# A change to a kernel

A Trainium2 kernel in Tile. Each change is traced through the code before it is run; then its result is given, and at the end why.

## The inputs

The reference program's inputs, by name, type and shape:

~~~text
x: float32 [2, 2048, 512]
ctx_1024: float32 [2, 128, 512]
mask_BxSxS2_ik1: int32 [2, 2048, 128]
L0_xattn_Wq: float32 [512, 1024]
L0_xattn_bq: float32 [1024]
L0_xattn_Wk: float32 [512, 1024]
L0_xattn_bk: float32 [1024]
L0_xattn_Wv: float32 [512, 1024]
L0_xattn_bv: float32 [1024]
L0_xattn_Wo: float32 [1024, 512]
L0_xattn_bo: float32 [512]
L0_xattn_gamma: float32 [512]
L0_xattn_beta: float32 [512]
L1_xattn_Wq: float32 [512, 512]
L1_xattn_Wk: float32 [512, 512]
L1_xattn_Wv: float32 [512, 512]
L1_xattn_Wo: float32 [512, 512]
L1_xattn_bo: float32 [512]
L1_xattn_ln_gamma: float32 [512]
L1_xattn_ln_beta: float32 [512]
~~~

## The kernel

This version passes the check below.

~~~python
import math
from contextlib import ExitStack
import concourse.bass as bass
import concourse.tile as tile
from concourse import mybir
from concourse.masks import make_identity
from concourse._compat import with_exitstack
F32 = mybir.dt.float32
AF = mybir.ActivationFunctionType
ALU = mybir.AluOpType
AX = mybir.AxisListType
PSUM = bass.MemoryType.PSUM
DRAM = bass.MemoryType.DRAM
P = 128
TB = 512
NQ = TB // P
EPS_LN = 1e-5
EPS_SM = 1e-15
@with_exitstack
def two_cross_attentions(
    ctx: ExitStack,
    tc: tile.TileContext,
    x: bass.AP,
    xT: bass.AP,
    cT: bass.AP,
    maskT: bass.AP,
    wq0: bass.AP,
    bq0: bass.AP,
    wk0: bass.AP,
    bk0: bass.AP,
    wv0: bass.AP,
    bv0: bass.AP,
    wo0: bass.AP,
    bo0: bass.AP,
    g0: bass.AP,
    b0: bass.AP,
    g0c: bass.AP,
    b0c: bass.AP,
    wq1: bass.AP,
    wq1n: bass.AP,
    wk1: bass.AP,
    wv1: bass.AP,
    wo1: bass.AP,
    bo1: bass.AP,
    g1: bass.AP,
    b1: bass.AP,
    out: bass.AP,
):
    nc = tc.nc
    B, S, D = x.shape
    K = maskT.shape[1]
    E = wv0.shape[1]
    H = 16
    DK = E // H
    HD = D // H
    assert K == P and DK == 64 and HD == 32
    ND = D // P
    NE = E // P
    NG = H // 4
    SPB = S // TB
    NB = B * SPB
    scaling = 1.0 / math.sqrt(HD)
    def where(t):
        return t // SPB, (t % SPB) * TB
    E_ = mybir.EngineType
    ctx.enter_context(
        tc.manual_schedule(engines={E_.PE, E_.Activation, E_.DVE, E_.Pool, E_.SP})
    )
    const = ctx.enter_context(tc.tile_pool(name="const", bufs=1))
    xs = ctx.enter_context(tc.tile_pool(name="xs", bufs=4))
    dram = ctx.enter_context(tc.tile_pool(name="dram", bufs=1, space=DRAM))
    p_sc = ctx.enter_context(tc.tile_pool(name="p_sc", bufs=1, space=PSUM))
    p_mm = ctx.enter_context(tc.tile_pool(name="p_mm", bufs=2, space=PSUM))
    p_av = ctx.enter_context(tc.tile_pool(name="p_av", bufs=2, space=PSUM))
    def sc_tiles(name, shape):
        return [p_sc.tile([P, *shape], F32, tag=f"sc{n}", name=f"{name}_{n}") for n in range(2)]
    def mm_tile(name):
        return p_mm.tile([P, TB], F32, tag="mm", name=name)
    def av_tile(name):
        return p_av.tile([P, TB], F32, tag="av", name=name)
    ident = const.tile([P, P], F32, tag="ident", name="ident")
    make_identity(nc, ident)
    mhalf = const.tile([P, 1], F32, tag="mhalf", name="mhalf")
    nc.vector.memset(mhalf, -0.5)
    ones = const.tile([P, 32], F32, tag="ones", name="ones")
    nc.vector.memset(ones, 1.0)
    idle = mm_tile("idle")
    for _ in range(6):
        nc.tensor.matmul(idle[:, :P], ident, ident, start=True, stop=True)
    one_row = const.tile([4, P], F32, tag="one_row", name="one_row")
    nc.vector.memset(one_row, 1.0)
    sel = const.tile([P, NG, K], F32, tag="sel", name="sel")
    for g in range(NG):
        for r in range(4):
            rows = slice(32 * r, 32 * (r + 1))
            nc.vector.tensor_scalar(
                sel[rows, g, :], ident[rows, 32 * r + g : 32 * r + g + 1].to_broadcast([32, K]),
                -1.0, None, ALU.mult,
            )
    rel = const.tile([P, 1], F32, tag="rel", name="rel")
    ncs = const.tile([P, NB * NE], F32, tag="ncs", name="ncs")
    k1 = const.tile([P, NG, B * K], F32, tag="k1", name="k1")
    v1 = const.tile([P, B, D], F32, tag="v1", name="v1")
    wide = const.tile([P, 2 * ND, TB], F32, tag="wide", name="wq0")
    wq0s = wide.rearrange("p c m -> p (c m)").rearrange("p (n c m) -> p n c m", n=NG, c=ND)
    def chunks(w):
        return w.rearrange("(c p) m -> p c m", p=P)
    def columns(pool, v, name, queue=nc.sync):
        sb = pool.tile(list(v.shape), F32, tag=name, name=name)
        queue.dma_start(sb, v)
        return sb
    def row(pool, v, name, tag=None):
        sb = pool.tile([P, v.shape[1]], F32, tag=tag or name, name=name)
        nc.sync.dma_start(sb, v.partition_broadcast(P).rearrange("p o m -> p (o m)"))
        return sb
    u_dram = {
        (t, g): dram.tile([P, 2 * TB], F32, tag=f"u_{t}_{g}", name=f"u_{t}_{g}")
        for t in range(NB)
        for g in range(NG)
    }
    top_dram = {
        (t, g): dram.tile([P, 2], F32, tag=f"top_{t}_{g}", name=f"top_{t}_{g}")
        for t in range(NB)
        for g in range(NG)
    }
    rows_dram = [dram.tile([2 * NG, 4, TB], F32, tag=f"rows_{t}", name=f"rows_{t}") for t in range(NB)]
    halves = [range(0, NB // 2), range(NB // 2, NB)]
    den_dram = [
        dram.tile([len(h) * H, TB], F32, tag=f"den_{n}", name=f"den_{n}") for n, h in enumerate(halves)
    ]
    r_dram = [
        dram.tile([len(h) * H, TB], F32, tag=f"r_{n}", name=f"r_{n}") for n, h in enumerate(halves)
    ]
    def den_rows(of, t, g):
        r0 = (t % (NB // 2)) * H + 4 * g
        return of[t // (NB // 2)][r0 : r0 + 4, :]
    fours = ctx.enter_context(tc.tile_pool(name="fours", bufs=4))
    big = ctx.enter_context(tc.tile_pool(name="big", bufs=4))
    eight = ctx.enter_context(tc.tile_pool(name="eight", bufs=8))
    four = ctx.enter_context(tc.tile_pool(name="four", bufs=4))
    uTs, rs, zs, ys, open0 = {}, {}, {}, {}, {}
    def fetch_u(t, g):
        u = big.tile([P, 2, TB], F32, tag="big", name=f"uT_{t}_{g}")
        nc.sync.dma_start(u.rearrange("p j q -> p (j q)"), u_dram[t, g])
        uTs[t, g] = u
    def fetch_r(t, g):
        r = four.tile([P, TB], F32, tag="q", name=f"r_{t}_{g}")
        nc.sync.dma_start(r, den_rows(r_dram, t, g).unsqueeze(1).to_broadcast([4, 32, TB]))
        rs[t, g] = r
    def normalise(t, g):
        u, r = uTs[t, g], rs.pop((t, g))
        nc.gpsimd.tensor_tensor(u, u, r.unsqueeze(1).to_broadcast([P, 2, TB]), ALU.mult)
    def load_residual(t, i):
        b, q0 = where(t)
        z = eight.tile([P, D], F32, tag="z", name=f"z_{t}_{i}")
        nc.sync.dma_start(z, x[b, q0 + i * P : q0 + (i + 1) * P, :])
        zs[t, i] = z
    def residual(t, i):
        nc.gpsimd.tensor_tensor(zs[t, i], zs[t, i], bo0s, ALU.add)
    all_sums = {}
    def sums0(n, pool, tag, bufs):
        all_sums[n] = pool.tile([P, TB], F32, tag=tag, bufs=bufs, name=f"sums0_{n}")
        nc.sync.dma_start(all_sums[n][n * P // 2 : (n + 1) * P // 2, :], den_dram[n])
    def reciprocals0(n):
        rows = slice(n * P // 2, (n + 1) * P // 2)
        sums = all_sums[n][rows, :]
        nc.vector.tensor_scalar(sums, sums, rel[rows, :], None, ALU.add)
        nc.vector.reciprocal(sums, sums)
        nc.sync.dma_start(r_dram[n], sums)
    with tc.tile_pool(name="w1", bufs=1) as w1, tc.tile_pool(name="a2", bufs=2) as a2, tc.tile_pool(
        name="a3", bufs=3
    ) as a3, tc.tile_pool(name="a4", bufs=4) as a4:
        cTs = w1.tile([P, ND, B * K], F32, tag="cT", name="cT")
        first = w1.tile([P, 2 * ND, TB], F32, tag="first", name="wk0")
        wk0s = first.rearrange("p c m -> p (c m)").rearrange("p (n c m) -> p n c m", n=NG, c=ND)
        for c in (slice(0, 2), slice(2, 4)):
            nc.scalar.dma_start(cTs[:, c, :], cT[:, c, :])
            nc.sync.dma_start(wk0s[:, 0, c, :], wk0[:, 0, c, :])
        bk0s = columns(w1, bk0, "bk0", nc.scalar)
        bq0s = columns(w1, bq0, "bq0", nc.scalar)
        def load_x(t):
            b, q0 = where(t)
            pool, tag = (big, "big") if t // 2 % 2 else (xs, "xt")
            tiles = []
            for h in range(2):
                xt = pool.tile([P, 2, TB], F32, tag=tag, name=f"xt_{t}_{h}")
                nc.sync.dma_start(xt, xT[b, q0 // TB, h])
                tiles.append(xt)
            xts[t] = tiles
        def load_mask(t):
            b, q0 = where(t)
            m = a4.tile([P, TB], F32, tag="mask", name=f"mask_{t}")
            nc.gpsimd.dma_start(m, maskT[b, :, q0 : q0 + TB])
            return m
        xts = {}
        load_x(0)
        nc.sync.dma_start(wq0s[:, 0], wq0[:, 0])
        bo1s = row(eight, bo1, "bo1", "z")
        b0s = row(const, b0, "b0")
        nc.gpsimd.tensor_tensor(b0s, b0s, bo1s, ALU.add)
        masks = {0: load_mask(0), 1: load_mask(1)}
        load_x(1)
        wv0s = []
        for c in range(ND):
            w = big.tile([P, 2, TB], F32, tag="big", name=f"wv0_{c}")
            wv0s.append(w.rearrange("p n q -> p (n q)"))
            nc.sync.dma_start(wv0s[c], wv0[c * P : (c + 1) * P, :])
        bv0s = [row(eight, bv0[:, n * TB : (n + 1) * TB], f"bv0_{n}", "z") for n in range(E // TB)]
        for n in range(1, NG):
            nc.sync.dma_start(wk0s[:, n], wk0[:, n])
            nc.sync.dma_start(wq0s[:, n], wq0[:, n])
        k0 = w1.tile([P, NE, B * K], F32, tag="k0", name="k0")
        v0 = w1.tile([P, B, E], F32, tag="v0", name="v0")
        def keys0(e):
            ps = mm_tile(f"psk0_{e}")
            for c in range(ND):
                nc.tensor.matmul(
                    ps[:, : B * K], wk0s[:, e // 2, c, (e % 2) * P : (e % 2 + 1) * P], cTs[:, c, :],
                    start=(c == 0), stop=(c == ND - 1),
                )
            nc.scalar.activation(
                k0[:, e, :], ps[:, : B * K], AF.Identity, bias=bk0s[:, e : e + 1]
            )
        def values0(b, n):
            ps = mm_tile(f"psv0_{b}_{n}")
            at = slice(n * TB, (n + 1) * TB)
            for c in range(ND):
                nc.tensor.matmul(
                    ps, cTs[:, c, b * K : (b + 1) * K], wv0s[c][:, at],
                    start=(c == 0), stop=(c == ND - 1),
                )
            nc.vector.tensor_tensor(v0[:, b, at], ps, bv0s[n], ALU.add)
        s1 = w1.tile([P, NG, 2, P], F32, tag="s1", name="s1")
        s2 = w1.tile([P, NG, 2, P], F32, tag="s2", name="s2")
        s4 = w1.tile([P, NG, 2, P], F32, tag="s4", name="s4")
        db0 = w1.tile([P, NE], F32, tag="db0", name="db0")
        def halves0(g):
            return [
                [wq0s[:, g, 2 * k : 2 * k + 2, m * P : (m + 1) * P] for k in range(2)]
                for m in range(2)
            ]
        def weight_sums(g):
            (a11, a12), (a21, a22) = halves0(g)
            nc.vector.tensor_tensor(s1[:, g], a21, a22, ALU.add)
            nc.vector.tensor_tensor(a21, a11, a21, ALU.subtract)
            nc.vector.tensor_tensor(s2[:, g], s1[:, g], a11, ALU.subtract)
            nc.vector.tensor_tensor(s4[:, g], a12, s2[:, g], ALU.subtract)
        token_sums = {}
        def sums_tile(p, n, c):
            return eight.tile([P, TB], F32, tag="z", name=f"t{n}_{p}_{c}")
        def token_sums_1(p):
            (b11, _), (b12, b22) = xts[2 * p], xts[2 * p + 1]
            for c in range(2):
                t1, t2 = sums_tile(p, 1, c), sums_tile(p, 2, c)
                nc.vector.tensor_tensor(t1, b12[:, c], b11[:, c], ALU.subtract)
                nc.vector.tensor_tensor(t2, b22[:, c], t1, ALU.subtract)
                token_sums[p, c] = t1, t2
        def token_sums_2(p):
            (_, b21), (b12, b22) = xts[2 * p], xts[2 * p + 1]
            for c in range(2):
                t1, t2 = token_sums[p, c]
                nc.vector.tensor_tensor(b12[:, c], b22[:, c], b12[:, c], ALU.subtract)
                t4 = sums_tile(p, 4, c)
                nc.vector.tensor_tensor(t4, b21[:, c], t2, ALU.subtract)
                token_sums[p, c] = t1, t2, t4
        queries = {}
        def queries0(t, e):
            ps = mm_tile(f"psq0_{t}_{e}")
            for c in range(ND):
                nc.tensor.matmul(
                    ps, wq0s[:, e // 2, c, (e % 2) * P : (e % 2 + 1) * P], xts[t][c // 2][:, c % 2, :],
                    start=(c == 0), stop=(c == ND - 1),
                )
            q = four.tile([P, TB], F32, tag="q", name=f"q0_{t}_{e}")
            nc.scalar.activation(q, ps, AF.Identity, bias=bq0s[:, e : e + 1])
            queries[t, e] = q
        def queries_pair(p, g, before):
            a, b = 2 * p, 2 * p + 1
            e0, e1 = 2 * g, 2 * g + 1
            (a11, a12), (a21, a22) = halves0(g)
            (b11, b21), (b12, b22) = xts[a], xts[b]
            t1, t2, t4 = zip(*(token_sums[p, c] for c in range(2)))
            def product(n, w, x, tile_of):
                ps = tile_of(f"ps{n}_{p}_{g}")
                for c in range(2):
                    nc.tensor.matmul(
                        ps, w[:, c, :], x[c] if isinstance(x, tuple) else x[:, c, :],
                        start=(c == 0), stop=(c == 1),
                    )
                return ps
            def q_tile(t, e):
                queries[t, e] = four.tile([P, TB], F32, tag="q", name=f"q0_{t}_{e}")
                return queries[t, e]
            def add(out, ps, sb, bias=None):
                if bias is None:
                    nc.vector.tensor_tensor(out, ps, sb, ALU.add)
                else:
                    nc.vector.scalar_tensor_tensor(
                        out=out, in0=ps, scalar=bias, in1=sb, op0=ALU.add, op1=ALU.add
                    )
            less1 = db0[:, e0 : e0 + 1]
            c11 = q_tile(a, e0)
            ps = product(1, a11, b11, mm_tile)
            nc.scalar.activation(c11, ps, AF.Identity, bias=bq0s[:, e1 : e1 + 1])
            exponentials0(*before[0])
            c12 = q_tile(b, e0)
            add(c12, product(6, s2[:, g], t2, mm_tile), c11)
            c21 = q_tile(a, e1)
            add(c21, product(7, a21, b12, av_tile), c12)
            add(c11, product(2, a12, b21, av_tile), c11, less1)
            exponentials0(*before[1])
            c22 = q_tile(b, e1)
            ps = product(5, s1[:, g], t1, mm_tile)
            add(c22, ps, c21)
            add(c12, ps, c12, less1)
            add(c21, product(4, a22, t4, mm_tile), c21)
            add(c12, product(3, s4[:, g], b22, av_tile), c12)
        tops0, probs0 = {}, {}
        last4 = w1.tile([P, 4], F32, tag="last4", name="last4")
        order = [(2 * p + n, g) for p in range(NB // 2) for g in range(NG) for n in range(2)]
        def scores0(t, g):
            b, _ = where(t)
            st = sc_tiles(f"st_{t}_{g}", [2, TB])
            for n in range(2):
                q = queries.pop((t, 2 * g + n))
                for j in range(2):
                    rows = slice(j * DK, (j + 1) * DK)
                    nc.tensor.matmul(
                        st[n][:, j, :], k0[rows, 2 * g + n, b * K : (b + 1) * K], q[rows, :],
                        start=True, stop=True,
                    )
            pair = fours.tile([P, 2, 2, TB], F32, tag="p1", name=f"sm_{t}_{g}")
            n0 = 2 * (order.index((t, g)) - len(order) + 2)
            if n0 >= 0:
                top = last4[:, n0 : n0 + 2]
            else:
                top = a2.tile([P, 2], F32, tag="top", name=f"top_{t}_{g}")
            for n in range(2):
                sm = pair[:, n]
                nc.vector.tensor_tensor_reduce(
                    out=sm, in0=st[n], in1=masks[t].unsqueeze(1).to_broadcast([P, 2, TB]),
                    scale=1.0, scalar=-3.4028234e38, op0=ALU.mult, op1=ALU.max,
                    accum_out=top[:, n : n + 1],
                )
                probs0[t, 2 * g + n] = sm
            if n0 >= 0:
                return
            nc.sync.dma_start(top_dram[t, g], top)
            every = a2.tile([P, 2 * P], F32, tag="every", name=f"every_{t}_{g}")
            flat = top_dram[t, g].rearrange("p n -> (p n)").unsqueeze(0)
            nc.sync.dma_start(every, flat.to_broadcast([P, 2 * P]))
            tops0[t, g] = every
        def exponentials0(t, g):
            i = t * NE + 2 * g
            if (t, g) in tops0:
                top = a2.tile([P, 2], F32, tag="whole", name=f"whole_{t}_{g}")
                every = tops0.pop((t, g)).rearrange("p (q n) -> p n q", n=2)
                nc.vector.tensor_reduce(top, every, AX.X, ALU.max)
                nc.vector.tensor_scalar_mul(ncs[:, i : i + 2], top, -1.0)
            for n in range(2):
                s = probs0[t, 2 * g + n]
                nc.scalar.activation(s, s, AF.Exp, bias=ncs[:, i + n : i + n + 1])
                nc.gpsimd.tensor_tensor(
                    s, s, masks[t].unsqueeze(1).to_broadcast([P, 2, TB]), ALU.mult
                )
        def attend0(t, g):
            b, _ = where(t)
            p = [probs0[t, 2 * g + j // 2][:, j % 2, :] for j in range(4)]
            ps = av_tile(f"den0_{t}_{g}")
            for j in range(4):
                nc.tensor.matmul(ps[32 * j : 32 * (j + 1), :], ones, p[j], start=True, stop=True)
            den = a4.tile([P, TB], F32, tag="den", name=f"dens0_{t}_{g}")
            nc.scalar.copy(den, ps)
            u = a3.tile([P, 2, TB], F32, tag="u", name=f"u0_{t}_{g}")
            for half in range(2):
                ps = av_tile(f"psu0_{t}_{g}_{half}")
                for j in range(4):
                    d = (4 * g + j) * DK + half * 32
                    nc.tensor.matmul(
                        ps[32 * j : 32 * (j + 1), :], v0[:, b, d : d + 32], p[j],
                        start=True, stop=True,
                    )
                nc.scalar.copy(u[:, half, :], ps)
            nc.sync.dma_start(
                den_rows(den_dram, t, g), den.rearrange("(j n) q -> j n q", n=32)[:, 0, :]
            )
            nc.sync.dma_start(u_dram[t, g], u.rearrange("p j q -> p (j q)"))
        bo0s, g0s = row(const, bo0, "bo0"), row(const, g0, "g0")
        g1s, b1s = row(const, g1, "g1"), row(const, b1, "b1")
        b0cs = columns(const, b0c, "b0c")
        g0cs = columns(const, g0c, "g0c")
        wo0s = []
        def load_wo0():
            for n in range(NE // 2):
                w = xs.tile([P, 2, TB], F32, tag="xt", name=f"wo0_{n}")
                nc.sync.dma_start(w, chunks(wo0)[:, 2 * n : 2 * n + 2, :])
                wo0s.append(w)
        nc.vector.tensor_tensor(db0[:, :-1], bq0s[:, :-1], bq0s[:, 1:], ALU.subtract)
        for i in range(len(order) // 2):
            p, g = i // NG, i % NG
            steps0 = order[2 * i : 2 * i + 2]
            if g == (2 if p == 0 else 1) and p + 1 < NB // 2:
                for t in (2 * p + 2, 2 * p + 3):
                    load_x(t)
                    masks[t] = load_mask(t)
            if p == 0:
                for e in (2 * g, 2 * g + 1):
                    keys0(e)
            if i == 1:
                for n in range(E // TB):
                    values0(1, n)
            if i == 4:
                w = w1.tile([P, 2 * ND, TB], F32, tag="first", name="wkv1")
                wk1s, wv1s = w[:, :ND, :], w[:, ND:, :]
                nc.sync.dma_start(wk1s, chunks(wk1))
                nc.sync.dma_start(wv1s, chunks(wv1))
            if i == 12:
                sums0(0, w1, "sums0", 1)
            if i == 13:
                load_wo0()
            if i == 0:
                queries0(0, 0)
                queries0(0, 1)
            else:
                queries_pair(p, g, order[2 * i - 2 : 2 * i])
            if i == len(order) // 2 - 1:
                for n in range(NG):
                    fetch_u(0, n)
            scores0(*steps0[0])
            if i == 0:
                queries0(1, 0)
                queries0(1, 1)
                weight_sums(1)
            else:
                attend0(*order[2 * i - 2])
            if i == 0:
                token_sums_1(0)
            elif g == NG - 1 and p + 1 < NB // 2:
                token_sums_1(p + 1)
            scores0(*steps0[1])
            if i == 0:
                for n in range(E // TB):
                    values0(0, n)
                token_sums_2(0)
                weight_sums(2)
            elif i < len(order) // 2 - 1:
                attend0(*order[2 * i - 1])
            if g == NG - 1 and p + 1 < NB // 2:
                token_sums_2(p + 1)
            if i in (1, 2):
                weight_sums((3, 0)[i - 1])
        wq1s, wo1s = wide[:, :ND, :], wide[:, ND:, :]
        def values1(b):
            ps = mm_tile(f"psv1_{b}")
            for c in range(ND):
                nc.tensor.matmul(
                    ps, cTs[:, c, b * K : (b + 1) * K], wv1s[:, c, :],
                    start=(c == 0), stop=(c == ND - 1),
                )
            nc.scalar.copy(v1[:, b, :], ps)
        def keys1(g):
            ps = mm_tile(f"psk1_{g}")
            for c in range(ND):
                nc.tensor.matmul(
                    ps[:, : B * K], wk1s[:, c, g * P : (g + 1) * P], cTs[:, c, :],
                    start=(c == 0), stop=(c == ND - 1),
                )
            nc.scalar.copy(k1[:, g, :], ps[:, : B * K])
        two_ncs = w1.tile([P, NB * NE, 2], F32, tag="two_ncs", name="two_ncs")
        nM = w1.tile([P, 1], F32, tag="nM", name="nM")
        for i in range(NQ):
            load_residual(0, i)
        attend0(*order[-3])
        residual(0, 0)
        tr = av_tile("trtop")
        nc.tensor.transpose(tr[:4, :P], last4, ident)
        last = w1.tile([4, 1], F32, tag="last", name="last")
        nc.vector.tensor_reduce(last, tr[:4, :P], AX.X, ALU.max)
        diag = w1.tile([4, 4], F32, tag="diag", name="diag")
        nc.vector.tensor_scalar(diag, ident[:4, :4], last, -1.0, ALU.mult, ALU.mult)
        keys1(0)
        ps = av_tile("whole")
        nc.tensor.matmul(ps[:, :4], one_row, diag, start=True, stop=True)
        for n in range(2):
            t, g = order[n - 2]
            at = t * NE + 2 * g
            nc.vector.tensor_copy(ncs[:, at : at + 2], ps[:, 2 * n : 2 * n + 2])
        nc.vector.tensor_copy(two_ncs, ncs.unsqueeze(2).to_broadcast([P, NB * NE, 2]))
        nc.vector.tensor_reduce(nM, ncs, AX.X, ALU.min)
        exponentials0(*order[-2])
        keys1(1)
        trc = av_tile("trc")
        nc.tensor.transpose(trc[:, :P], two_ncs.rearrange("p i j -> p (i j)"), ident)
        nc.vector.tensor_scalar(rel, trc[:, 0:1], nM, 80.0, ALU.subtract, ALU.min)
        nc.scalar.activation(rel, rel, AF.Exp)
        nc.vector.tensor_scalar_mul(rel, rel, EPS_SM)
        keys1(2)
        exponentials0(*order[-1])
        reciprocals0(0)
        for g in range(NG):
            fetch_r(0, g)
            normalise(0, g)
        keys1(3)
        nc.sync.dma_start(wq1s, chunks(wq1))
        residual(0, 1)
        values1(0)
        attend0(*order[-2])
        values1(1)
        attend0(*order[-1])
        residual(0, 2)
        residual(0, 3)
    two = ctx.enter_context(tc.tile_pool(name="two", bufs=2))
    three = ctx.enter_context(tc.tile_pool(name="three", bufs=3))
    one = ctx.enter_context(tc.tile_pool(name="one", bufs=1))
    late = ctx.enter_context(tc.tile_pool(name="late", bufs=12))
    small = ctx.enter_context(tc.tile_pool(name="small", bufs=8))
    def statistics(z, name, scaled=True):
        bn = small.tile([P, 6], F32, tag="bn", name=f"bn{name}")
        nc.vector.bn_stats(bn, z)
        mv = small.tile([P, 2], F32, tag="mv", name=f"mv{name}")
        nc.vector.bn_aggr(mv, bn)
        rstd = small.tile([P, 1], F32, tag="rstd", name=f"rstd{name}")
        nc.vector.tensor_scalar_add(rstd, mv[:, 1:2], EPS_LN)
        nc.gpsimd.tensor_tensor(rstd, rstd, mhalf, ALU.pow)
        if not scaled:
            return rstd, mv[:, 0:1]
        shift = small.tile([P, 1], F32, tag="shift", name=f"shift{name}")
        nc.vector.tensor_scalar_mul(shift, mv[:, 0:1], -1.0)
        nc.gpsimd.tensor_tensor(shift, shift, rstd, ALU.mult)
        return rstd, shift
    def project0(t, i, half):
        if half == 0:
            open0[t, i] = (av_tile if t == 0 and i < 2 else mm_tile)(f"pso0_{t}_{i}")
        ps = open0[t, i]
        for n in range(4 * half, 4 * half + 4):
            nc.tensor.matmul(
                ps, uTs[t, n // 2][:, n % 2, i * P : (i + 1) * P], wo0s[n // 2][:, n % 2, :],
                start=(n == 0), stop=(n == NE - 1),
            )
    def rest0(t, i):
        z = zs[t, i]
        nc.vector.tensor_tensor(z, open0.pop((t, i)), z, ALU.add)
    def moments0(t, i):
        z = zs[t, i]
        zs[t, i] = z, statistics(z, f"0_{t}_{i}")
    def norm0(t, i):
        z, (rstd, shift) = zs[t, i]
        nc.scalar.activation(z, z, AF.Identity, bias=shift, scale=rstd)
        y = late.tile([P, D], F32, tag="y", name=f"y_{t}_{i}")
        nc.gpsimd.tensor_tensor(y, z, g0s, ALU.mult)
        nc.gpsimd.tensor_tensor(y, y, b0s, ALU.add)
        zs[t, i], ys[t, i] = z, y
    yTs, q1s = {}, {}
    def turn(t, half):
        if half == 0:
            yTs[t] = one.tile([P, ND, TB], F32, tag="yT", name=f"yT_{t}")
        rows = range(2 * half, 2 * half + 2)
        at = slice(rows[0] * P, (rows[-1] + 1) * P)
        for c in range(ND):
            tr = (mm_tile if c % 2 else av_tile)(f"tr_{t}_{c}_{half}")
            for i in rows:
                z = zs[t, i]
                nc.tensor.transpose(tr[:, i * P : (i + 1) * P], z[:, c * P : (c + 1) * P], ident)
            if half == 1 and c % 2:
                nc.vector.tensor_scalar(
                    yTs[t][:, c, at], tr[:, at], g0cs[:, c : c + 1], b0cs[:, c : c + 1],
                    ALU.mult, ALU.add,
                )
            else:
                nc.scalar.activation(
                    yTs[t][:, c, at], tr[:, at], AF.Identity,
                    bias=b0cs[:, c : c + 1], scale=g0cs[:, c : c + 1],
                )
    turned = {}
    def turn_whole(t):
        yTs[t] = one.tile([P, ND, TB], F32, tag="yT", name=f"yT_{t}")
        turned[t] = sc_tiles(f"tr_{t}", [2, TB])
        for c in range(ND):
            tr = turned[t][c // 2][:, c % 2, :]
            for i in range(NQ):
                nc.tensor.transpose(
                    tr[:, i * P : (i + 1) * P], zs[t, i][:, c * P : (c + 1) * P], ident
                )
            nc.scalar.activation(yTs[t][:, c, :], tr, AF.Copy, scale=g0cs[:, c : c + 1])
    tsums = {}
    LO, HI = slice(0, TB // 2), slice(TB // 2, TB)
    def sums_of_turned(t, part):
        yT, trs = yTs[t], turned[t]
        if part == 0:
            tsums[t] = [
                one.tile([P, 2, TB // 2], F32, tag=f"ts{n}", name=f"ts{n}_{t}") for n in (1, 2, 4)
            ]
        t1, t2, t4 = tsums[t]
        def less(out, k, c, at, sb):
            nc.vector.scalar_tensor_tensor(
                out=out, in0=trs[k][:, c, at], scalar=g0cs[:, 2 * k + c : 2 * k + c + 1], in1=sb,
                op0=ALU.mult, op1=ALU.subtract,
            )
        if part == 0:
            for c in range(2):
                less(t1[:, c], 0, c, HI, yT[:, c, LO])
            return
        for c in range(2):
            less(t2[:, c], 1, c, HI, t1[:, c])
        for c in range(2):
            less(yT[:, c, HI], 1, c, HI, yT[:, c, HI])
        for c in range(2):
            less(t4[:, c], 1, c, LO, t2[:, c])
    def bias_of_queries1():
        w = one.tile([P, NG, D], F32, tag="ctx", name="wq1n")
        nc.sync.dma_start(w, chunks(wq1n))
        beta = late.tile([P, D], F32, tag="y", name="beta")
        nc.sync.dma_start(beta, b0.partition_broadcast(P).rearrange("p o m -> p (o m)"))
        bias_parts.extend((w, beta))
    bias_parts = []
    bq1 = one.tile([P, NG], F32, tag="bq1", name="bq1")
    db1 = one.tile([P, 2], F32, tag="db1", name="db1")
    def bias_sums1():
        w, beta = bias_parts
        for g in range(NG):
            nc.vector.tensor_tensor(w[:, g, :], w[:, g, :], beta, ALU.mult)
        nc.vector.tensor_reduce(bq1, w, AX.X, ALU.add)
        nc.vector.tensor_tensor(db1, bq1[:, :2], bq1[:, 2:], ALU.subtract)
    def halves1():
        return [
            [wq1s[:, 2 * k : 2 * k + 2, m * TB // 2 : (m + 1) * TB // 2] for k in range(2)]
            for m in range(2)
        ]
    w1s = [one.tile([P, 2, TB // 2], F32, tag=f"ws{n}", name=f"ws{n}") for n in (1, 2, 4)]
    def weight_sums1(part):
        (a11, a12), (a21, a22) = halves1()
        s1, s2, s4 = w1s
        if part == 0:
            nc.vector.tensor_tensor(s1, a21, a22, ALU.add)
            nc.vector.tensor_tensor(s2, s1, a11, ALU.subtract)
            nc.vector.tensor_tensor(s4, a12, s2, ALU.subtract)
        else:
            nc.vector.tensor_tensor(a21, a11, a21, ALU.subtract)
    products = {}
    def product1(t, n):
        (a11, a12), (a21, a22) = halves1()
        s1, s2, s4 = w1s
        t1, t2, t4 = tsums[t]
        yT = yTs[t]
        w, y = {
            1: (a11, yT[:, :2, LO]), 2: (a12, yT[:, 2:, LO]), 3: (s4, yT[:, 2:, HI]), 4: (a22, t4),
            5: (s1, t1), 6: (s2, t2), 7: (a21, yT[:, :2, HI]),
        }[n]
        ps = (av_tile if n == 2 else mm_tile)(f"psq1_{t}_{n}").rearrange("p (m q) -> p m q", m=2)
        for m in range(2):
            for c in range(2):
                nc.tensor.matmul(
                    ps[:, m, :], w[:, c, m * P : (m + 1) * P], y[:, c, :],
                    start=(c == 0), stop=(c == 1),
                )
        products[t, n] = ps
        if n == 1:
            q1s[t] = two.tile([P, NG, TB], F32, tag="q1", name=f"q1_{t}")
            for m in range(2):
                nc.scalar.activation(
                    q1s[t][:, m, LO], ps[:, m, :], AF.Identity, bias=bq1[:, 2 + m : 3 + m]
                )
    def add1(t, n):
        q, ps = q1s[t], products.pop((t, n))
        c11, c12, c21, c22 = q[:, :2, LO], q[:, :2, HI], q[:, 2:, LO], q[:, 2:, HI]
        def biased(out, sb):
            for m in range(2):
                nc.vector.scalar_tensor_tensor(
                    out=out[:, m], in0=ps[:, m, :], scalar=db1[:, m : m + 1], in1=sb[:, m],
                    op0=ALU.add, op1=ALU.add,
                )
        if n == 2:
            biased(c11, c11)
        elif n == 5:
            nc.vector.tensor_tensor(c22, ps, c21, ALU.add)
            biased(c12, c12)
        else:
            out, sb = {6: (c12, c11), 7: (c21, c12), 4: (c21, c21), 3: (c12, c12)}[n]
            nc.vector.tensor_tensor(out, ps, sb, ALU.add)
    def queries1(t, g, half):
        if g == 0 and half == 0:
            q1s[t] = two.tile([P, NG, TB], F32, tag="q1", name=f"q1_{t}")
        at = slice(half * TB // 2, (half + 1) * TB // 2)
        ps = mm_tile(f"psq1_{t}_{g}_{half}")
        for c in range(ND):
            nc.tensor.matmul(
                ps[:, at], wq1s[:, c, g * P : (g + 1) * P], yTs[t][:, c, at],
                start=(c == 0), stop=(c == ND - 1),
            )
        nc.scalar.copy(q1s[t][:, g, at], ps[:, at])
    def maxima(t, g):
        b, _ = where(t)
        ps = sc_tiles(f"mx_{t}_{g}", [2, NQ, K])
        for i in range(NQ):
            for r in range(4):
                rows = slice(32 * r, 32 * (r + 1))
                nc.tensor.matmul(
                    ps[r // 2][:, r % 2, i, :], q1s[t][rows, g, i * P : (i + 1) * P],
                    k1[rows, g, b * K : (b + 1) * K], start=True, stop=True,
                )
        to = tops.rearrange("p i (r n) -> p r i n", n=32)[:, :, :, g : g + 1]
        to = to.rearrange("p r i o -> p r (i o)")
        nc.vector.tensor_reduce(to[:, 2:], ps[1], AX.X, ALU.max)
        if t == NB - 1:
            nc.vector.tensor_reduce(to[:, :2], ps[0], AX.X, ALU.max)
            return
        e = fours.tile([P, 4, NQ, K], F32, tag="p1", name=f"e_{t}_{g}")
        less = three.tile([P, 2, NQ], F32, tag="less", name=f"less_{t}_{g}")
        nc.vector.tensor_scalar_mul(less, to[:, 2:, :], -scaling)
        for r in range(2, 4):
            for i in range(NQ):
                nc.scalar.activation(
                    e[:, r, i, :], ps[1][:, r - 2, i, :], AF.Exp, bias=less[:, r - 2, i : i + 1],
                    scale=scaling,
                )
        nc.vector.tensor_reduce(to[:, :2], ps[0], AX.X, ALU.max)
        nc.vector.tensor_tensor(
            e[:, :2], ps[0], to[:, :2, :].unsqueeze(3).to_broadcast([P, 2, NQ, K]), ALU.subtract
        )
        nc.scalar.activation(e[:, :2], e[:, :2], AF.Exp, scale=scaling)
        open_x[t, g] = e
    def sums1(t, g):
        to = sums.rearrange("p i r n -> p r i n")[:, :, :, g : g + 1]
        nc.vector.tensor_reduce(
            to.rearrange("p r i o -> p r (i o)"), open_x.pop((t, g)), AX.X, ALU.add
        )
    tTs, probs1, open_x = {}, {}, {}
    def shares1(t):
        share = tops.rearrange("p i (r n) -> p i r n", n=32)[:, :, :, NG : 2 * NG]
        nc.vector.reciprocal(share, sums)
    def turn_maxima(t):
        tr = av_tile(f"trm_{t}")
        for i in range(NQ):
            nc.tensor.transpose(tr[:, i * P : (i + 1) * P], tops[:, i, :], ident)
        tT = one.tile([P, TB], F32, tag="tT", name=f"tT_{t}")
        nc.vector.tensor_copy(tT, tr)
        tTs[t] = tT
        if t == NB - 1:
            return
        for r in range(4):
            nc.sync.dma_start(rows_dram[t][:, r, :], tT[32 * r : 32 * r + 2 * NG, :])
        for g in range(NG):
            p1 = fours.tile([P, 2, 2, TB], F32, tag="p1", name=f"p1_{t}_{g}").rearrange("p a b q -> p (a b) q")
            nc.sync.dma_start(p1, rows_dram[t][g].unsqueeze(0).to_broadcast([P, 4, TB]))
            probs1[t, g] = p1
        for g in range(NG):
            fetch_r1(t, g)
    def fetch_r1(t, g):
        r = three.tile([P, TB], F32, tag="r1", bufs=4, name=f"r1_{t}_{g}")
        nc.sync.dma_start(r, rows_dram[t][NG + g].unsqueeze(1).to_broadcast([4, 32, TB]))
        dens1[t, g] = r
    ctxs, dens1 = {}, {}
    def scores1(t, g):
        b, _ = where(t)
        last = t == NB - 1
        ps = sc_tiles(f"s1_{t}_{g}", [2, TB])
        for r in range(4):
            rows = slice(32 * r, 32 * (r + 1))
            nc.tensor.matmul(
                ps[r // 2][:, r % 2, :], k1[rows, g, b * K : (b + 1) * K], q1s[t][rows, g, :],
                start=True, stop=not last,
            )
        if last:
            for r in range(4):
                rows = slice(32 * r, 32 * (r + 1))
                nc.tensor.matmul(
                    ps[r // 2][:, r % 2, :], sel[rows, g, :], tTs[t][rows, :], start=False, stop=True
                )
            p1 = fours.tile([P, 2, 2, TB], F32, tag="p1", name=f"p1_{t}_{g}")
            p1 = p1.rearrange("p a b q -> p (a b) q")
        else:
            p1 = probs1[t, g]
        for n in range(2):
            at = slice(2 * n, 2 * n + 2)
            if last:
                nc.scalar.activation(p1[:, at], ps[n], AF.Exp, scale=scaling)
            else:
                nc.vector.tensor_tensor(p1[:, at], ps[n], p1[:, at], ALU.subtract)
        probs1[t, g] = p1
    def exponentials1(t, g):
        p1 = probs1[t, g]
        nc.scalar.activation(p1, p1, AF.Exp, scale=scaling)
    def attend1(t, g):
        b, _ = where(t)
        p1 = probs1.pop((t, g))
        if g == 0:
            if t == NB - 2:
                tiles = [big.tile([P, 2, TB], F32, tag="big", name=f"ctx_{t}_{n}") for n in range(2)]
            else:
                tile_ = one.tile([P, NG, TB], F32, tag="ctx", name=f"ctx_{t}")
                tiles = [tile_[:, :2], tile_[:, 2:]]
            ctxs[t] = [tiles[n // 2][:, n % 2, :] for n in range(NG)]
        if t == NB - 1:
            ps = av_tile(f"den1_{t}_{g}")
            for r in range(4):
                nc.tensor.matmul(
                    ps[32 * r : 32 * (r + 1), :], ones, p1[:, r, :], start=True, stop=True
                )
            den = three.tile([P, TB], F32, tag="r1", bufs=4, name=f"dens1_{t}_{g}")
            nc.scalar.copy(den, ps)
            dens1[t, g] = den
        ps = av_tile(f"u1_{t}_{g}")
        for r in range(4):
            h = 4 * g + r
            nc.tensor.matmul(
                ps[32 * r : 32 * (r + 1), :], v1[:, b, h * HD : (h + 1) * HD], p1[:, r, :],
                start=True, stop=True,
            )
        if t == NB - 1:
            nc.scalar.copy(ctxs[t][g], ps)
            return
        nc.vector.tensor_tensor(ctxs[t][g], ps, dens1.pop((t, g)), ALU.mult)
    def divide1(t, g):
        den = dens1.pop((t, g))
        nc.vector.reciprocal(den, den)
        nc.vector.tensor_tensor(ctxs[t][g], ctxs[t][g], den, ALU.mult)
    open1 = {}
    def project1(t, i, part=None):
        if part != 1:
            open1[t, i] = (av_tile if part == 0 and i > 1 and t == NB - 1 else mm_tile)(f"pso1_{t}_{i}")
        ps = open1[t, i]
        gs = range(NG) if part is None else range(2 * part, 2 * part + 2)
        for g in gs:
            nc.tensor.matmul(
                ps, ctxs[t][g][:, i * P : (i + 1) * P], wo1s[:, g, :],
                start=(g == 0), stop=(g == NG - 1),
            )
    def rest1(t, i):
        y = ys[t, i]
        nc.vector.tensor_tensor(y, open1.pop((t, i)), y, ALU.add)
    def moments1(t, i, scaled=True):
        y = ys[t, i]
        ys[t, i] = y, statistics(y, f"1_{t}_{i}", scaled)
    def whiten1(t, i):
        y, (rstd, shift) = ys[t, i]
        nc.scalar.activation(y, y, AF.Identity, bias=shift, scale=rstd)
    def gamma1(t, i):
        nc.gpsimd.tensor_tensor(ys[t, i][0], ys[t, i][0], g1s, ALU.mult)
    def beta1(t, i):
        nc.gpsimd.tensor_tensor(ys[t, i][0], ys[t, i][0], b1s, ALU.add)
    def norm1(t, i):
        whiten1(t, i)
        gamma1(t, i)
        beta1(t, i)
    def norm1_vector(t, i):
        (y, (rstd, mean)), ps = ys[t, i], open1.pop((t, i))
        nc.vector.scalar_tensor_tensor(
            out=ps, in0=ps, scalar=mean, in1=g1s, op0=ALU.subtract, op1=ALU.mult
        )
        nc.vector.scalar_tensor_tensor(out=y, in0=ps, scalar=rstd, in1=b1s, op0=ALU.mult, op1=ALU.add)
    def store(t, i):
        b, q0 = where(t)
        nc.sync.dma_start(out[b, q0 + i * P : q0 + (i + 1) * P, :], ys.pop((t, i))[0])
    X, M, S, V, E, Y, O, W = maxima, turn_maxima, scores1, attend1, project1, rest1, norm1, store
    U, G, F, A, D0, J, K0, I = (
        sums1, shares1, load_residual, fetch_r, reciprocals0, rest0, moments0, moments1
    )
    C, P1, L, N, R, Pr, Z, T, Q = divide1, exponentials1, fetch_u, normalise, residual, project0, norm0, turn, queries1
    BL, BS, WS = (lambda _: bias_of_queries1()), (lambda _: bias_sums1()), (lambda _, part: weight_sums1(part))
    TW, TS, PQ, AQ = turn_whole, sums_of_turned, product1, add1
    def steps(t):
        n, f, l = t + 1, t + 2, t - 1
        if n == NB:
            return [
                (X, t, 0), (V, l, 3), (W, l - 1, 3), (X, t, 1), (E, l, 0), (Y, l, 0), (I, l, 0), (X, t, 2),
                (E, l, 1), (Y, l, 1), (I, l, 1), (O, l, 0), (X, t, 3), (E, l, 2), (Y, l, 2), (I, l, 2),
                (O, l, 1), (W, l, 0), (M, t), (E, l, 3, 0), (O, l, 2), (W, l, 1), (S, t, 0), (E, l, 3, 1), (Y, l, 3),
                (I, l, 3), (O, l, 3), (W, l, 2), (S, t, 1), (V, t, 0), (C, t, 0), (S, t, 2), (V, t, 1),
                (C, t, 1), (W, l, 3), (S, t, 3), (V, t, 2), (C, t, 2), (V, t, 3), (C, t, 3),
            ]
        loads = [(F, f, 0), (F, f, 1), (F, f, 2), (F, f, 3), (A, f, 0), (A, f, 1), (A, f, 2), (A, f, 3)]
        fetches = [(L, f, 0), (L, f, 1), (L, f, 2), (L, f, 3)]
        if t == -1:
            return [
                (Pr, n, 0, 0), *loads, (Pr, n, 1, 0), (Pr, n, 2, 0), (Pr, n, 3, 0), *fetches[:2],
                (Pr, n, 0, 1), (J, n, 0), (K0, n, 0), (R, f, 0), (R, f, 1), (Pr, n, 1, 1), (J, n, 1), (K0, n, 1),
                (Z, n, 0), (Pr, n, 2, 1), (J, n, 2), (K0, n, 2), (Z, n, 1), (N, f, 0), (Pr, n, 3, 1), (J, n, 3),
                (K0, n, 3), *fetches[2:], (T, n, 0), (Z, n, 2), (N, f, 1), (Q, n, 0, 0), (Z, n, 3),
                (Q, n, 1, 0), (Q, n, 2, 0), (Q, n, 3, 0), (T, n, 1), (D0, 1), (N, f, 2), (N, f, 3),
                (Q, n, 0, 1), (Q, n, 1, 1), (Q, n, 2, 1), (Q, n, 3, 1), (X, n, 0), (BL, n), (Pr, f, 0, 0),
                (Pr, f, 0, 1), (U, n, 0), (R, f, 2), (R, f, 3),
            ]
        if t == 0:
            return [
                (X, t, 1), (J, n, 0), (K0, n, 0), *loads, (Pr, n, 1, 0), (Z, n, 0), (Pr, n, 1, 1), (U, t, 1), (BS, n),
                (X, t, 2), (J, n, 1), (K0, n, 1), (Pr, n, 2, 0), (Z, n, 1), (Pr, n, 2, 1), (U, t, 2), (WS, n, 0), (X, t, 3),
                (J, n, 2), (Pr, n, 3, 0), (Pr, n, 3, 1), (J, n, 3), *fetches, (U, t, 3), (G, t),
                (K0, n, 2), (K0, n, 3), (T, n, 0), (Z, n, 2), (Q, n, 0, 0), (M, t), (Z, n, 3), (Q, n, 1, 0),
                (Q, n, 2, 0), (Q, n, 3, 0), (T, n, 1), (N, f, 0), (Q, n, 0, 1), (Q, n, 1, 1), (S, t, 0),
                (P1, t, 0), (N, f, 1), (R, f, 0), (Q, n, 2, 1), (S, t, 1), (P1, t, 1), (V, t, 0), (N, f, 2),
                (Pr, f, 0, 0), (S, t, 2), (P1, t, 2), (V, t, 1), (N, f, 3), (Pr, f, 0, 1), (S, t, 3),
                (P1, t, 3), (V, t, 2), (Q, n, 3, 1), (WS, n, 1), (R, f, 1), (R, f, 2),
            ]
        start = [
            (X, t, 0), (J, n, 0), (K0, n, 0), *loads, *([(V, l, 3)] if t == 1 else []), (Pr, n, 1, 0), (Z, n, 0),
            *([(R, n, 2)] if t > 1 else []), (Pr, n, 1, 1), (U, t, 0), (X, t, 1), (J, n, 1), (K0, n, 1),
            (Pr, n, 2, 0), (Z, n, 1), (R, n, 3), (Pr, n, 2, 1), (U, t, 1), (X, t, 2), (J, n, 2), (K0, n, 2),
            (Pr, n, 3, 0), (Z, n, 2), (Pr, n, 3, 1), (U, t, 2), (J, n, 3), *fetches, (X, t, 3), (K0, n, 3),
            (E, l, 0), (Y, l, 0), (U, t, 3), (G, t), (Z, n, 3), (E, l, 1), (Y, l, 1), (I, l, 0), (I, l, 1),
        ]
        if n == NB - 1:
            return start + [
                (E, l, 2), (O, l, 0), (M, t), (TW, n), (Y, l, 2), (I, l, 2), (TS, n, 0), (PQ, n, 1), (O, l, 1),
                (PQ, n, 2), (TS, n, 1), (O, l, 2), (PQ, n, 6), (S, t, 0), (P1, t, 0), (AQ, n, 6), (AQ, n, 2),
                (W, l, 0), (PQ, n, 7), (PQ, n, 5), (AQ, n, 7), (S, t, 1), (P1, t, 1), (V, t, 0), (AQ, n, 5),
                (W, l, 1), (PQ, n, 4), (PQ, n, 3), (S, t, 2), (P1, t, 2), (AQ, n, 4), (AQ, n, 3), (V, t, 1), (W, l, 2),
                (E, l, 3, 0), (S, t, 3), (P1, t, 3), (E, l, 3, 1), (Y, l, 3), (V, t, 2), (I, l, 3), (O, l, 3),
            ]
        return start + [
            (N, f, 0), (E, l, 2), (O, l, 0), (M, t), (TW, n), (Y, l, 2), (I, l, 2), (N, f, 1), (E, l, 3),
            (TS, n, 0), (TS, n, 1), (Y, l, 3), (I, l, 3), (PQ, n, 1), (O, l, 1), (PQ, n, 2), (O, l, 2), (N, f, 2),
            (S, t, 0), (P1, t, 0), (PQ, n, 6), (PQ, n, 7), (AQ, n, 6), (AQ, n, 2), (AQ, n, 7), (N, f, 3),
            (S, t, 1), (P1, t, 1), (V, t, 0), (O, l, 3), (R, f, 0), (W, l, 0), (PQ, n, 5), (PQ, n, 4), (AQ, n, 5),
            (AQ, n, 4), (S, t, 2), (P1, t, 2), (V, t, 1), (W, l, 1), (PQ, n, 3), (AQ, n, 3), (Pr, f, 0, 0), (S, t, 3),
            (P1, t, 3), (V, t, 2), (W, l, 2), (Pr, f, 0, 1), (V, t, 3), (W, l, 3), (R, f, 1),
        ]
    def go(steps):
        for step, of, *rest in steps:
            if 0 <= of < NB:
                step(of, *rest)
    tops = one.tile([P, NQ, P], F32, tag="tops", name="tops")
    nc.gpsimd.memset(tops, 0.0)
    sums = one.tile([P, NQ, 4, NG], F32, tag="sums", name="sums")
    sums0(1, three, "r1", 4)
    for t in range(-1, NB):
        go(steps(t))
        if t == -1:
            nc.sync.dma_start(wo1s, chunks(wo1))
    t = NB - 1
    for i in range(NQ):
        project1(t, i, 0)
    for i in range(NQ):
        project1(t, i, 1)
        if i < 2:
            rest1(t, i)
            moments1(t, i)
            whiten1(t, i)
        else:
            ps = open1[t, i]
            nc.vector.tensor_tensor(ps, ps, ys[t, i], ALU.add)
            ys[t, i] = ys[t, i], statistics(ps, f"1_{t}_{i}", False)
        if i == 1:
            gamma1(t, 0)
        if i == 2:
            beta1(t, 0)
    gamma1(t, 1)
    beta1(t, 1)
    for i in (0, 2, 3, 1):
        if i > 1:
            norm1_vector(t, i)
        store(t, i)
def kernel(**inputs):
    import numpy as np
    import concourse.bacc as bacc
    from concourse.bass_utils import run_bass_kernel_spmd
    a = {k: np.asarray(v) for k, v in inputs.items()}
    x, cx, mask = a["x"], a["ctx_1024"], a["mask_BxSxS2_ik1"]
    def columns(v):
        return v.reshape(-1, P).T
    def fours(w):
        return w.reshape(w.shape[0] // P, P, -1, 2 * P).transpose(1, 2, 0, 3)
    wo0 = a["L0_xattn_Wo"]
    laid = {
        "x": x,
        "xT": x.reshape(x.shape[0], -1, TB, 2, 2, P).transpose(0, 1, 3, 5, 4, 2),
        "cT": cx.reshape(-1, cx.shape[-1] // P, P).transpose(2, 1, 0),
        "maskT": mask.transpose(0, 2, 1),
        "wq0": fours(a["L0_xattn_Wq"]),
        "bq0": columns(a["L0_xattn_bq"]),
        "wk0": fours(a["L0_xattn_Wk"]),
        "bk0": columns(a["L0_xattn_bk"]),
        "wv0": a["L0_xattn_Wv"],
        "bv0": a["L0_xattn_bv"][None],
        "wo0": wo0.reshape(4, 4, 2, 32, -1).transpose(0, 2, 1, 3, 4).reshape(wo0.shape),
        "bo0": a["L0_xattn_bo"][None],
        "g0": a["L0_xattn_gamma"][None],
        "b0": a["L0_xattn_beta"][None],
        "g0c": columns(a["L0_xattn_gamma"]),
        "b0c": columns(a["L0_xattn_beta"]),
        "wq1": a["L1_xattn_Wq"].T,
        "wq1n": a["L1_xattn_Wq"],
        "wk1": a["L1_xattn_Wk"].T,
        "wv1": a["L1_xattn_Wv"].T,
        "wo1": a["L1_xattn_Wo"].T,
        "bo1": a["L1_xattn_bo"][None],
        "g1": a["L1_xattn_ln_gamma"][None],
        "b1": a["L1_xattn_ln_beta"][None],
    }
    nc = bacc.Bacc("TRN2", target_bir_lowering=False, num_devices=1)
    arrays, args = {}, []
    for name, v in laid.items():
        v = np.ascontiguousarray(v)
        arrays[f"in_{name}_dram"] = v
        args.append(
            nc.dram_tensor(f"in_{name}_dram", v.shape, mybir.dt.from_np(v.dtype), kind="ExternalInput").ap()
        )
    res = nc.dram_tensor("out_0_dram", x.shape, F32, kind="ExternalOutput").ap()
    with tile.TileContext(nc) as tc:
        two_cross_attentions(tc, *args, res)
    r = run_bass_kernel_spmd(nc, [arrays], core_ids=[0])
    return r.results[0]["out_0_dram"]
~~~

## The check

Each version is built for the chip and then run in the instruction-level simulator with its race detector on. The run must end, and the outputs must be finite and agree with the reference within bounds. A version can fail by a data race, a semaphore race, a deadlock, NaN or inf, wrong values, a read of memory that it has not written, or a refusal by the build. The simulator fills memory that was never written with NaN and refuses most reads of bytes that still belong to an earlier tile. Tile gives a tile its slot at its first write; tiles of one tag take their slots in the order in which the code first writes them, while other ready work may be reordered; a deadlock over slots is found when the kernel is built.

## Change 1, to the kernel above

~~~diff
--- before.py
+++ after.py
@@ -575,13 +575,18 @@
     def turn_whole(t):
         yTs[t] = one.tile([P, ND, TB], F32, tag="yT", name=f"yT_{t}")
         turned[t] = sc_tiles(f"tr_{t}", [2, TB])
-        for c in range(ND):
-            tr = turned[t][c // 2][:, c % 2, :]
-            for i in range(NQ):
-                nc.tensor.transpose(
-                    tr[:, i * P : (i + 1) * P], zs[t, i][:, c * P : (c + 1) * P], ident
-                )
-            nc.scalar.activation(yTs[t][:, c, :], tr, AF.Copy, scale=g0cs[:, c : c + 1])
+        for k, pair in enumerate(turned[t]):
+            for c in range(2):
+                for i in range(NQ):
+                    nc.tensor.transpose(
+                        pair[:, c, i * P : (i + 1) * P],
+                        zs[t, i][:, (2 * k + c) * P : (2 * k + c + 1) * P], ident,
+                    )
+            for c in range(2):
+                at = 2 * k + c
+                nc.scalar.activation(
+                    yTs[t][:, at, :], pair[:, c, :], AF.Copy, scale=g0cs[:, at : at + 1]
+                )
     tsums = {}
     LO, HI = slice(0, TB // 2), slice(TB // 2, TB)
     def sums_of_turned(t, part):
@@ -615,12 +620,15 @@
     bias_parts = []
     bq1 = one.tile([P, NG], F32, tag="bq1", name="bq1")
     db1 = one.tile([P, 2], F32, tag="db1", name="db1")
-    def bias_sums1():
+    def bias_products1():
         w, beta = bias_parts
         for g in range(NG):
-            nc.vector.tensor_tensor(w[:, g, :], w[:, g, :], beta, ALU.mult)
-        nc.vector.tensor_reduce(bq1, w, AX.X, ALU.add)
-        nc.vector.tensor_tensor(db1, bq1[:, :2], bq1[:, 2:], ALU.subtract)
+            nc.gpsimd.tensor_tensor(w[:, g, :], w[:, g, :], beta, ALU.mult)
+    def bias_sum1(g):
+        w, _ = bias_parts
+        nc.scalar.activation(w[:, g, :], w[:, g, :], AF.Copy, accum_out=bq1[:, g : g + 1])
+        if g == NG - 1:
+            nc.gpsimd.tensor_tensor(db1, bq1[:, :2], bq1[:, 2:], ALU.subtract)
     def halves1():
         return [
             [wq1s[:, 2 * k : 2 * k + 2, m * TB // 2 : (m + 1) * TB // 2] for k in range(2)]
@@ -631,11 +639,11 @@
         (a11, a12), (a21, a22) = halves1()
         s1, s2, s4 = w1s
         if part == 0:
-            nc.vector.tensor_tensor(s1, a21, a22, ALU.add)
-            nc.vector.tensor_tensor(s2, s1, a11, ALU.subtract)
-            nc.vector.tensor_tensor(s4, a12, s2, ALU.subtract)
+            nc.gpsimd.tensor_tensor(s1, a21, a22, ALU.add)
+            nc.gpsimd.tensor_tensor(s2, s1, a11, ALU.subtract)
+            nc.gpsimd.tensor_tensor(s4, a12, s2, ALU.subtract)
         else:
-            nc.vector.tensor_tensor(a21, a11, a21, ALU.subtract)
+            nc.gpsimd.tensor_tensor(a21, a11, a21, ALU.subtract)
     products = {}
     def product1(t, n):
         (a11, a12), (a21, a22) = halves1()
@@ -856,7 +864,8 @@
         sums1, shares1, load_residual, fetch_r, reciprocals0, rest0, moments0, moments1
     )
     C, P1, L, N, R, Pr, Z, T, Q = divide1, exponentials1, fetch_u, normalise, residual, project0, norm0, turn, queries1
-    BL, BS, WS = (lambda _: bias_of_queries1()), (lambda _: bias_sums1()), (lambda _, part: weight_sums1(part))
+    BL, BP, BS = (lambda _: bias_of_queries1()), (lambda _: bias_products1()), (lambda _, g: bias_sum1(g))
+    WS = lambda _, part: weight_sums1(part)
     TW, TS, PQ, AQ = turn_whole, sums_of_turned, product1, add1
     def steps(t):
         n, f, l = t + 1, t + 2, t - 1
@@ -882,14 +891,14 @@
             ]
         if t == 0:
             return [
-                (X, t, 1), (J, n, 0), (K0, n, 0), *loads, (Pr, n, 1, 0), (Z, n, 0), (Pr, n, 1, 1), (U, t, 1), (BS, n),
-                (X, t, 2), (J, n, 1), (K0, n, 1), (Pr, n, 2, 0), (Z, n, 1), (Pr, n, 2, 1), (U, t, 2), (WS, n, 0), (X, t, 3),
+                (X, t, 1), (J, n, 0), (K0, n, 0), *loads, (WS, n, 0), (Pr, n, 1, 0), (Z, n, 0), (BP, n), (Pr, n, 1, 1), (U, t, 1),
+                (X, t, 2), (J, n, 1), (K0, n, 1), (Pr, n, 2, 0), (Z, n, 1), (Pr, n, 2, 1), (U, t, 2), (X, t, 3),
                 (J, n, 2), (Pr, n, 3, 0), (Pr, n, 3, 1), (J, n, 3), *fetches, (U, t, 3), (G, t),
                 (K0, n, 2), (K0, n, 3), (T, n, 0), (Z, n, 2), (Q, n, 0, 0), (M, t), (Z, n, 3), (Q, n, 1, 0),
                 (Q, n, 2, 0), (Q, n, 3, 0), (T, n, 1), (N, f, 0), (Q, n, 0, 1), (Q, n, 1, 1), (S, t, 0),
-                (P1, t, 0), (N, f, 1), (R, f, 0), (Q, n, 2, 1), (S, t, 1), (P1, t, 1), (V, t, 0), (N, f, 2),
-                (Pr, f, 0, 0), (S, t, 2), (P1, t, 2), (V, t, 1), (N, f, 3), (Pr, f, 0, 1), (S, t, 3),
-                (P1, t, 3), (V, t, 2), (Q, n, 3, 1), (WS, n, 1), (R, f, 1), (R, f, 2),
+                (P1, t, 0), (BS, n, 0), (N, f, 1), (R, f, 0), (Q, n, 2, 1), (S, t, 1), (P1, t, 1), (BS, n, 1), (V, t, 0), (N, f, 2),
+                (Pr, f, 0, 0), (S, t, 2), (P1, t, 2), (BS, n, 2), (V, t, 1), (N, f, 3), (Pr, f, 0, 1), (S, t, 3),
+                (P1, t, 3), (BS, n, 3), (V, t, 2), (Q, n, 3, 1), (R, f, 1), (R, f, 2), (WS, n, 1),
             ]
         start = [
             (X, t, 0), (J, n, 0), (K0, n, 0), *loads, *([(V, l, 3)] if t == 1 else []), (Pr, n, 1, 0), (Z, n, 0),
@@ -901,9 +910,9 @@
         if n == NB - 1:
             return start + [
                 (E, l, 2), (O, l, 0), (M, t), (TW, n), (Y, l, 2), (I, l, 2), (TS, n, 0), (PQ, n, 1), (O, l, 1),
-                (PQ, n, 2), (TS, n, 1), (O, l, 2), (PQ, n, 6), (S, t, 0), (P1, t, 0), (AQ, n, 6), (AQ, n, 2),
-                (W, l, 0), (PQ, n, 7), (PQ, n, 5), (AQ, n, 7), (S, t, 1), (P1, t, 1), (V, t, 0), (AQ, n, 5),
-                (W, l, 1), (PQ, n, 4), (PQ, n, 3), (S, t, 2), (P1, t, 2), (AQ, n, 4), (AQ, n, 3), (V, t, 1), (W, l, 2),
+                (PQ, n, 2), (TS, n, 1), (O, l, 2), (PQ, n, 6), (AQ, n, 6), (S, t, 0), (P1, t, 0), (W, l, 0), (PQ, n, 7),
+                (AQ, n, 7), (PQ, n, 5), (AQ, n, 5), (S, t, 1), (P1, t, 1), (V, t, 0), (W, l, 1), (PQ, n, 4), (AQ, n, 4),
+                (AQ, n, 2), (PQ, n, 3), (S, t, 2), (P1, t, 2), (AQ, n, 3), (V, t, 1), (W, l, 2),
                 (E, l, 3, 0), (S, t, 3), (P1, t, 3), (E, l, 3, 1), (Y, l, 3), (V, t, 2), (I, l, 3), (O, l, 3),
             ]
         return start + [
~~~

### Trace

1. The hunks, in order.
- `turn_whole`: the 8 transposes of one `sc` tile (tags `sc0`, `sc1`, [128, 2, 512] fp32, 2 banks each) now precede its two ScalarE copies into `yT`.
- `bias_sums1` is split: products on GpSimd over `w` (tag `ctx`, pool `one`, bufs 1) and `beta` (tag `y`, bufs 12); sums by ScalarE `accum_out` into `bq1` columns; `db1` on GpSimd.
- `weight_sums1`: moved to GpSimd; touches `ws1/ws2/ws4` and `wq1s` inside `wide`.
- Aliases `BP`, `BS`, `WS`.
- `t == 0` list: `WS 0` and `BP` earlier, `BS 0..3` late, `WS 1` last.
- `n == NB - 1` list: `PQ`/`AQ` reordered; tags `mm` (bufs 2), `av` (bufs 2), tile `q1`.

2. Sizes. `two_ncs` is [128, NB·NE, 2] and is transposed as 128 columns, so NB·8·2 = 128 and NB = 8. The penultimate list runs at t = 6, n = 7, l = 5. PSUM holds sc0 2 + sc1 2 + mm 2 + av 2 = 8 banks.

3. `turn_whole`. k=0, c=1 reads `z[:, 128:256]` and writes `yT[:, 1]` with `g0cs[:, 1]`; k=1, c=1 gives at=3, columns 384:512. The old mapping `c // 2, c % 2` gave the same pairs. Each `pair[:, c]` is one bank, fully written by i = 0..3 before its copy. Values are unchanged.

4. Bias: is the `ctx` slot free in time? `w` is written in `BL` at t = -1. The next tile of the tag is `ctx_0`, allocated in `attend1(0, 0)`, first written by `nc.vector.tensor_tensor(ctxs[t][g], ps, dens1.pop((t, g)), ALU.mult)`. In the new list `(V, t, 0)` comes after `(BS, n, 1)` but before `(BS, n, 2)` and `(BS, n, 3)`. With one slot, this VectorE write waits for the release of `w`, which needs `bias_sum1(3)` on ScalarE. All engines are under `manual_schedule`, and the Trainium skill, "PSUM — Partial Sum Buffer", states that the ScalarE, VectorE and GpSimd queues are strict FIFO. Question: does anything ahead of `BS 2` or `BS 3` on ScalarE need a VectorE instruction placed after that write?

5. Running the stretch by engine, t = 0.
- VectorE: subtracts of `S(0,1)`, the `ctx_0` write of `V(0,0)`, then the subtracts of `S(0,2)`: `nc.vector.tensor_tensor(p1[:, at], ps[n], p1[:, at], ALU.subtract)`.
- ScalarE: `P1(0,1)`, `BS 1`, `P1(0,2)`, `BS 2`, `P1(0,3)`, `BS 3`.
- `P1(0,2)` is `nc.scalar.activation(p1, p1, AF.Exp, scale=scaling)` on `probs1[0, 2]`, which reads what the `S(0,2)` subtracts write.

The chain closes on itself: the `ctx_0` write waits for the slot, the slot waits for `BS 2` and `BS 3`, `BS 2` stands behind `P1(0,2)`, `P1(0,2)` waits for the `S(0,2)` subtract, and that subtract stands behind the `ctx_0` write. In the passing code the last reader of `w` was the `tensor_reduce` in `(BS, n)` near the head of the list, long before `V(0,0)`. Does a second slot exist? Only `t == NB - 2` diverts to `big` tiles; for t = 0 the line is `one.tile([P, NG, TB], F32, tag="ctx", ...)`, and no `bufs` override is given. With each engine kept in the written order, this is a slot cycle that the build meets.

6. Could reordering open the cycle? It would take the `S(0,2)` subtracts passing the stalled write, or `BS 2`/`BS 3` passing `P1(0,2)`. The code of `manual_schedule` is not printed. The step lists are written as each engine's order, and on that reading neither move is available.

7. Other accesses of the bias path. `BP` reads `w` and `beta` in SBUF, legal for GpSimd; both were loaded in `BL`. `beta` is released after `BP`, which now sits slightly earlier than the old `BS`, so the `y` tag loses no room. Each `bias_sum1(g)` writes its own column of `bq1`; `db1` follows g = 3 and reads all four. The first readers are `product1(2, 1)` and `add1(2, 2)` at t = 1, later in the code. Whether the builder accepts `AF.Copy` with `accum_out`, and whether the accumulator starts at zero per instruction, the Trainium skill does not say beyond the accumulator adding along the free dimension; a refusal there would come during tracing, before scheduling.

8. `weight_sums1`. Part 0 reads `wq1s`, loaded in the first phase after the last `wq0s` reader; all operands are SBUF from partition 0 over 128 partitions, so no Q7 core reads what another core wrote. Part 1 overwrites `a21`, which is `wq1s[:, 0:2, 256:512]`. Its last plain reader is `(Q, n, 3, 1)` with columns 384:512, written earlier in the list, and `s1` used the old `a21` in part 0. `product1(2, 7)` reads the new one at t = 1. The order holds.

9. Penultimate list, arithmetic. After PQ1, c11 = P1 + bq1[2+m]. AQ6: c12 = P6 + c11. AQ7: c21 = P7 + c12. AQ5: c22 = P5 + c21, then c12 += P5 + db1. AQ4: c21 += P4. AQ2: c11 += P2 + db1, required after AQ6, which holds. AQ3: c12 += P3. AQ7 precedes AQ5 and AQ5 precedes AQ4, as needed. Values match.

10. Penultimate list, `mm` slots. Allocation order: pso1_5_2 (freed by `Y l 2`), psq1, psq6, psq7, psq5, psq4, psq3, pso1_5_3. Each product's add now follows it at once, so psq7 takes psq1's slot, psq5 takes psq6's, psq4 psq7's, psq3 psq5's, and each release is written earlier. No cycle here.

11. Penultimate list, `av` slots. Order: trm_6, psq1_7_2, u1_6_0, u1_6_1, u1_6_2. psq2 stays live until `AQ 2`, now after `V(6,0)`. u1_6_0 takes the slot of trm_6, freed by the `tT` copy. u1_6_1 needs one of the two, and both the `V(6,0)` multiply and `AQ 2` are written before `V(6,1)`. Two slots suffice.

12. `sc` tiles in that list: `tr_7` is last read in `TS n 1`, which precedes `(S, t, 0)`, the next writer of the tags.

13. Weighing. Steps 3 and 8 to 12 close. Step 5 gives a cycle through the single `ctx` slot that holds whenever ScalarE and VectorE keep the written order; it is met at t = 0 while the kernel is built, before any value is computed. A refusal of `AF.Copy` with `accum_out` is only possible and is not shown by any printed line, so it ranks below. The forecast is a deadlock over the `ctx` slot, found at build.

Verdict before the run: it deadlocks (chance of passing: 7 in 100).

### Result

The version deadlocked.

~~~text
DeadlockException: Deadlock detected!
Tile ctx_0_3054 (needed by I-3060, InstTensorTensor from kernel.py::820) is waiting for a slot of tag 'ctx' of pool 'one' (bufs=1); all of that tag's slots are held by wq1n_2690.
Tile uT_3_0_3312 (needed by I-3313, InstDMACopy from kernel.py::144) is waiting for a slot of tag 'big' of pool 'big' (bufs=4); all of that tag's slots are held by uT_2_0_2890, uT_2_1_2892, uT_2_2_2894, uT_2_3_2896.
Tile s1_0_3_0_3088 (needed by I-3090, InstMatmult from kernel.py::767) is waiting for a slot of tag 'sc0' of pool 'p_sc' (bufs=1); all of that tag's slots are held by s1_0_2_0_3067.
If the tiles on a line above must be live at the same time, raise bufs= for their tag or give some of them another tag.
  line 1007, in kernel: with tile.TileContext(nc) as tc:
~~~

## Trying a fix

Step 5 found this cycle: I-3060 is the `ctx_0` write of `(V, t, 0)`, and `wq1n_2690` holds the one `ctx` slot until `(BS, n, 3)`. The `sc0` line is the stalled `S(0,3)`; the `big` line, `uT_3_0` behind `uT_2`, follows in the t = 1 list.

~~~diff
--- before.py
+++ after.py
@@ -897,7 +897,8 @@
                 (K0, n, 2), (K0, n, 3), (T, n, 0), (Z, n, 2), (Q, n, 0, 0), (M, t), (Z, n, 3), (Q, n, 1, 0),
                 (Q, n, 2, 0), (Q, n, 3, 0), (T, n, 1), (N, f, 0), (Q, n, 0, 1), (Q, n, 1, 1), (S, t, 0),
-                (P1, t, 0), (BS, n, 0), (N, f, 1), (R, f, 0), (Q, n, 2, 1), (S, t, 1), (P1, t, 1), (BS, n, 1), (V, t, 0), (N, f, 2),
-                (Pr, f, 0, 0), (S, t, 2), (P1, t, 2), (BS, n, 2), (V, t, 1), (N, f, 3), (Pr, f, 0, 1), (S, t, 3),
-                (P1, t, 3), (BS, n, 3), (V, t, 2), (Q, n, 3, 1), (R, f, 1), (R, f, 2), (WS, n, 1),
+                (P1, t, 0), (BS, n, 0), (N, f, 1), (R, f, 0), (Q, n, 2, 1), (S, t, 1), (P1, t, 1), (BS, n, 1),
+                (BS, n, 2), (BS, n, 3), (V, t, 0), (N, f, 2),
+                (Pr, f, 0, 0), (S, t, 2), (P1, t, 2), (V, t, 1), (N, f, 3), (Pr, f, 0, 1), (S, t, 3),
+                (P1, t, 3), (V, t, 2), (Q, n, 3, 1), (R, f, 1), (R, f, 2), (WS, n, 1),
             ]
         start = [
~~~

All four sums now precede `(V, t, 0)`. On ScalarE they stand behind `P1(0,1)`, whose VectorE subtracts precede the `ctx_0` write, so the slot frees without that write. `db1` moves ahead of `(N, f, 2)` on GpSimd but waits only for those sums. No space is added. The remaining risk is a fault that the build hid, chiefly the values of `AF.Copy` with `accum_out`; a pass is likely. Chance of passing: 86 in 100.

The patched version passed the check.

The pass confirms that with `(BS, n, 2)` and `(BS, n, 3)` ahead of `(V, t, 0)` the build finishes and the values agree; nothing ran on a chip. The patch cures the fault for the check. It gives up interleaving those two sums with `(P1, t, 2)` and `(P1, t, 3)`. A tag of its own for `wq1n` would also break the wait; it was not tried, and the 8 KiB more that it takes in each partition may not fit in SBUF. The forecast's "they stand behind `P1(0,1)`" is false of `(BS, n, 0)`, which precedes it.

## Why change 1 failed

The check's rule decides: a tile gets its slot at its first write, and a tag with one slot gives none until the holder's last use is done. Under `manual_schedule` an engine that waits there holds back everything written after it for that engine. Before the change, `bias_sums1` read `w` for the last time on VectorE, the engine of the next tile's first write, and ahead of it, so written order alone kept the wait for the slot out of a cycle.

On a chip. The build stops while the instructions are being ordered, so no program exists and nothing reaches a chip.

The trace in hindsight. Step 5 decided it. Step 10 is false in "Each product's add now follows it at once": `(S, t, 2)` and `(P1, t, 2)` stand between `(PQ, n, 3)` and `(AQ, n, 3)`; its conclusion on the `mm` slots still holds. Step 6 rested on the unprinted `manual_schedule`; the deadlock agrees with its reading that the written order is kept. The doubt about `AF.Copy` with `accum_out` is settled for the build and the simulator, since the patched version keeps that line.

To carry over. When uses of a tile are moved later or to another engine in a manually scheduled kernel, find the tile that needs its slot next; with bufs=1 it is the next tile of the tag. Check that every remaining use of the old tile, and all that it waits for, including the work queued ahead of it on its engine, can finish without the new tile's first write and without anything that waits for that write or is queued behind it.
